# Schedule of the weight-dequantisation pipeline on the Vector engine: unpack, zero-point and scale steps

A Trainium2 kernel in raw Bass, reviewed for correctness before it was run.

## The reference

~~~python
import numpy as np
import jax
import jax.numpy as jnp
def _softmax(x, axis=-1):
    return jax.nn.softmax(x, axis=axis)
def _gelu(x):
    return jax.nn.gelu(x, approximate=True)
def _silu(x):
    return jax.nn.silu(x)
def _sigmoid(x):
    return jax.nn.sigmoid(x)
def _layernorm(x, axis=-1, eps=1e-05):
    m = jnp.mean(x, axis=axis, keepdims=True)
    v = jnp.var(x, axis=axis, keepdims=True)
    return (x - m) / jnp.sqrt(v + eps)
def _scatter_add(tgt, idx, src, axis=0):
    return tgt.at[idx].add(src)
def _segment_sum(src, seg, n):
    return jax.ops.segment_sum(src, seg, n)
kernel_name = 'mk_xattn_ffn_d1_seqx_r8_d8fa98'
def setup_inputs(seed: int=0):
    np.random.seed(seed)
    _w = jnp.asarray
    def _rec_inputs():
        import jax
        import jax.numpy as jnp
        _rk = jax.random.key(seed)
        x = 7.22e-05 + 1 * jax.random.normal(jax.random.fold_in(_rk, 1), (32, 64, 512), jnp.float32)
        _lenS = 64 - jax.random.randint(jax.random.fold_in(_rk, 7), (32,), 0, max(1, 64 // 4) + 1, jnp.int32)
        _lenS2 = 64 - jax.random.randint(jax.random.fold_in(_rk, 8), (32,), 0, max(1, 64 // 4) + 1, jnp.int32)
        _ctx_4096P = jax.random.normal(jax.random.fold_in(_rk, 11), (32, 16, 512), jnp.float32)
        _ctx_4096c = jax.random.dirichlet(jax.random.fold_in(_rk, 511), 0.3 * jnp.ones((16,), jnp.float32), (32, 64))
        _ctx_4096t = jnp.einsum('bsk,bkd->bsd', _ctx_4096c, _ctx_4096P)
        _ctx_4096t = _ctx_4096t * jax.lax.rsqrt(jnp.mean(jnp.square(_ctx_4096t)) + 1e-12) * 0.953939
        ctx_4096 = 4.13588e-05 + 0.999923 * (_ctx_4096t + 0.3 * jax.random.normal(jax.random.fold_in(_rk, 611), (32, 64, 512), jnp.float32))
        return (x, ctx_4096)
    x, ctx_4096 = _rec_inputs()
    def _L0_xattn_setup():
        import jax, jax.numpy as jnp
        import numpy as np
        import math
        D_MODEL = 128
        NHEAD = 16
        MAX_SUP = 4
        DK = D_MODEL // NHEAD
        DM = D_MODEL * MAX_SUP
        B, S = (2, 128)
        key = jax.random.key(seed)
        ks = jax.random.split(key, 12)
        std = 0.02
        inp = {'q': jax.random.normal(ks[0], (B, S, DM), jnp.float32), 'k': jax.random.normal(ks[1], (B, S, DM), jnp.float32), 'v': jax.random.normal(ks[2], (B, S, DM), jnp.float32), 'Wq': jax.random.normal(ks[3], (DM, DM), jnp.float32) * std, 'bq': jnp.zeros((DM,), jnp.float32), 'Wk': jax.random.normal(ks[4], (DM, DM), jnp.float32) * std, 'bk': jnp.zeros((DM,), jnp.float32), 'Wv': jax.random.normal(ks[5], (DM, DM), jnp.float32) * std, 'bv': jnp.zeros((DM,), jnp.float32), 'interference': jax.random.normal(ks[6], (NHEAD, MAX_SUP, MAX_SUP), jnp.float32), 'amp': jnp.ones((1,), jnp.float32), 'Wo': jax.random.normal(ks[7], (DM, DM), jnp.float32) * std, 'bo': jnp.zeros((DM,), jnp.float32)}
        return inp
    _L0_xattn_all = _L0_xattn_setup()
    _L0_xattn_in = {k: v for k, v in _L0_xattn_all.items() if k in ('Wq', 'bq', 'Wk', 'bk', 'Wv', 'bv', 'interference', 'amp', 'Wo', 'bo')}
    del _L0_xattn_all
    def _L0_ffn_setup():
        import jax, jax.numpy as jnp
        import numpy as np
        HIDDEN = 512
        INTER = 1376
        GROUP = 128
        B, S = (4, 256)
        NIB = jnp.uint32(15)
        def _pack_rows(nib):
            r = nib.reshape(-1, 8, nib.shape[-1])
            shifts = (jnp.arange(8, dtype=jnp.uint32) * 4)[None, :, None]
            return jnp.sum(r << shifts, axis=1, dtype=jnp.uint32)
        def _pack_cols(nib):
            r = nib.reshape(nib.shape[0], -1, 8)
            shifts = (jnp.arange(8, dtype=jnp.uint32) * 4)[None, None, :]
            return jnp.sum(r << shifts, axis=2, dtype=jnp.uint32)
        def _dequant(qw, qz, sc, g_idx):
            shifts = jnp.arange(8, dtype=jnp.uint32) * 4
            wq = qw[:, None, :] >> shifts[None, :, None] & NIB
            wq = wq.reshape(-1, qw.shape[1]).astype(jnp.float32)
            zq = qz[:, :, None] >> shifts[None, None, :] & NIB
            zq = zq.reshape(qz.shape[0], -1).astype(jnp.float32) + 1.0
            return sc[g_idx] * (wq - zq[g_idx])
        key = jax.random.key(seed)
        ks = jax.random.split(key, 7)
        n_groups = HIDDEN // GROUP
        n_groups_d = INTER // GROUP
        x = jax.random.normal(ks[0], (B, S, HIDDEN), jnp.float32)
        nib_w_gu = jax.random.randint(ks[1], (HIDDEN, 2 * INTER), 0, 16).astype(jnp.uint32)
        nib_z_gu = jax.random.randint(ks[2], (n_groups, 2 * INTER), 0, 15).astype(jnp.uint32)
        qweight_gu = _pack_rows(nib_w_gu)
        qzeros_gu = _pack_cols(nib_z_gu)
        scales_gu = jax.random.uniform(ks[3], (n_groups, 2 * INTER), jnp.float32, 0.005, 0.02)
        g_idx_gu = jnp.arange(HIDDEN, dtype=jnp.int32) // GROUP
        nib_w_d = jax.random.randint(ks[4], (INTER, HIDDEN), 0, 16).astype(jnp.uint32)
        nib_z_d = jax.random.randint(ks[5], (n_groups_d, HIDDEN), 0, 15).astype(jnp.uint32)
        qweight_down = _pack_rows(nib_w_d)
        qzeros_down = _pack_cols(nib_z_d)
        scales_down = jax.random.uniform(ks[6], (n_groups_d, HIDDEN), jnp.float32, 0.005, 0.02)
        g_idx_down = jnp.arange(INTER, dtype=jnp.int32) // GROUP
        return {'x': x, 'qweight_gu': qweight_gu, 'qzeros_gu': qzeros_gu, 'scales_gu': scales_gu, 'g_idx_gu': g_idx_gu, 'qweight_down': qweight_down, 'qzeros_down': qzeros_down, 'scales_down': scales_down, 'g_idx_down': g_idx_down}
    _L0_ffn_all = _L0_ffn_setup()
    _L0_ffn_in = {k: v for k, v in _L0_ffn_all.items() if k in ('qweight_gu', 'qzeros_gu', 'scales_gu', 'g_idx_gu', 'qweight_down', 'qzeros_down', 'scales_down', 'g_idx_down')}
    del _L0_ffn_all
    return {'x': x, 'ctx_4096': ctx_4096, 'L0_xattn_Wq': _L0_xattn_in['Wq'], 'L0_xattn_bq': _L0_xattn_in['bq'], 'L0_xattn_Wk': _L0_xattn_in['Wk'], 'L0_xattn_bk': _L0_xattn_in['bk'], 'L0_xattn_Wv': _L0_xattn_in['Wv'], 'L0_xattn_bv': _L0_xattn_in['bv'], 'L0_xattn_interference': _L0_xattn_in['interference'], 'L0_xattn_amp': _L0_xattn_in['amp'], 'L0_xattn_Wo': _L0_xattn_in['Wo'], 'L0_xattn_bo': _L0_xattn_in['bo'], 'L0_ffn_qweight_gu': _L0_ffn_in['qweight_gu'], 'L0_ffn_qzeros_gu': _L0_ffn_in['qzeros_gu'], 'L0_ffn_scales_gu': _L0_ffn_in['scales_gu'], 'L0_ffn_g_idx_gu': _L0_ffn_in['g_idx_gu'], 'L0_ffn_qweight_down': _L0_ffn_in['qweight_down'], 'L0_ffn_qzeros_down': _L0_ffn_in['qzeros_down'], 'L0_ffn_scales_down': _L0_ffn_in['scales_down'], 'L0_ffn_g_idx_down': _L0_ffn_in['g_idx_down']}
def reference(x, ctx_4096, L0_xattn_Wq, L0_xattn_bq, L0_xattn_Wk, L0_xattn_bk, L0_xattn_Wv, L0_xattn_bv, L0_xattn_interference, L0_xattn_amp, L0_xattn_Wo, L0_xattn_bo, L0_ffn_qweight_gu, L0_ffn_qzeros_gu, L0_ffn_scales_gu, L0_ffn_g_idx_gu, L0_ffn_qweight_down, L0_ffn_qzeros_down, L0_ffn_scales_down, L0_ffn_g_idx_down):
    import jax
    import jax.numpy as jnp
    def _L0_xattn_ref(q, k, v, Wq, bq, Wk, bk, Wv, bv, interference, amp, Wo, bo):
        import jax, jax.numpy as jnp
        import numpy as np
        import math
        D_MODEL = 128
        NHEAD = 16
        MAX_SUP = 4
        DK = D_MODEL // NHEAD
        DM = D_MODEL * MAX_SUP
        B, S = (2, 128)
        b, s, dm = q.shape
        H, M = (interference.shape[0], interference.shape[1])
        dk = dm // (H * M)
        def proj(x, W, bias):
            y = x @ W.T + bias
            y = y.reshape(b, s, H, dk, M)
            return jnp.transpose(y, (0, 2, 1, 3, 4))
        qh = proj(q, Wq, bq)
        kh = proj(k, Wk, bk)
        vh = proj(v, Wv, bv)
        def interfere(x):
            return x + 0.1 * amp[0] * jnp.einsum('bhsdi,hij->bhsdj', x, interference)
        qh, kh, vh = (interfere(qh), interfere(kh), interfere(vh))
        scores = jnp.einsum('bhqdm,bhkdm->bhqkm', qh, kh) / math.sqrt(dk)
        weights = jax.nn.softmax(scores, axis=3)
        out = jnp.einsum('bhqkm,bhkdm->bhqdm', weights, vh)
        out = jnp.transpose(out, (0, 2, 1, 3, 4)).reshape(b, s, dm)
        return out @ Wo.T + bo
    def _L0_ffn_ref(x, qweight_gu, qzeros_gu, scales_gu, g_idx_gu, qweight_down, qzeros_down, scales_down, g_idx_down):
        import jax, jax.numpy as jnp
        import numpy as np
        HIDDEN = 512
        INTER = 1376
        GROUP = 128
        B, S = (4, 256)
        NIB = jnp.uint32(15)
        def _pack_rows(nib):
            r = nib.reshape(-1, 8, nib.shape[-1])
            shifts = (jnp.arange(8, dtype=jnp.uint32) * 4)[None, :, None]
            return jnp.sum(r << shifts, axis=1, dtype=jnp.uint32)
        def _pack_cols(nib):
            r = nib.reshape(nib.shape[0], -1, 8)
            shifts = (jnp.arange(8, dtype=jnp.uint32) * 4)[None, None, :]
            return jnp.sum(r << shifts, axis=2, dtype=jnp.uint32)
        def _dequant(qw, qz, sc, g_idx):
            shifts = jnp.arange(8, dtype=jnp.uint32) * 4
            wq = qw[:, None, :] >> shifts[None, :, None] & NIB
            wq = wq.reshape(-1, qw.shape[1]).astype(jnp.float32)
            zq = qz[:, :, None] >> shifts[None, None, :] & NIB
            zq = zq.reshape(qz.shape[0], -1).astype(jnp.float32) + 1.0
            return sc[g_idx] * (wq - zq[g_idx])
        w_gu = _dequant(qweight_gu, qzeros_gu, scales_gu, g_idx_gu)
        inter = jnp.einsum('bsh,hf->bsf', x, w_gu)
        gate, up = (inter[..., :INTER], inter[..., INTER:])
        h = jax.nn.silu(gate) * up
        w_d = _dequant(qweight_down, qzeros_down, scales_down, g_idx_down)
        return jnp.einsum('bsf,fh->bsh', h, w_d)
    x = x + _L0_xattn_ref(_layernorm(x, axis=-1), ctx_4096, ctx_4096, L0_xattn_Wq, L0_xattn_bq, L0_xattn_Wk, L0_xattn_bk, L0_xattn_Wv, L0_xattn_bv, L0_xattn_interference, L0_xattn_amp, L0_xattn_Wo, L0_xattn_bo)
    x = x + _L0_ffn_ref(_layernorm(x, axis=-1), L0_ffn_qweight_gu, L0_ffn_qzeros_gu, L0_ffn_scales_gu, L0_ffn_g_idx_gu, L0_ffn_qweight_down, L0_ffn_qzeros_down, L0_ffn_scales_down, L0_ffn_g_idx_down)
    return x
_drawn_inputs = setup_inputs
def setup_inputs(seed=0):
    import zlib
    import numpy as np
    out = dict(_drawn_inputs(seed))
    spreads = {'L0_xattn_bq': (0.0, 0.8),
     'L0_xattn_bk': (0.0, 0.8),
     'L0_xattn_bv': (0.0, 0.1),
     'L0_xattn_bo': (0.0, 0.1)}
    factors = {'L0_xattn_Wq': 4.326, 'L0_xattn_Wk': 4.162}
    for name, (base, spread) in spreads.items():
        noise = np.random.default_rng([zlib.crc32(name.encode()), seed]).standard_normal(out[name].shape)
        drawn = base * np.exp(spread * noise) if base else spread * noise
        out[name] = jnp.asarray(drawn.astype(out[name].dtype))
    for name, factor in factors.items():
        out[name] = (out[name] * factor).astype(out[name].dtype)
    return out
~~~

## The kernel before

This version deadlocked:

~~~text
DeadlockException: Deadlock detected!
simulate(): machine quiescent with 43 timeline(s) still parked — deadlock:
  core 0 I-105: parked on SemWait { wait: SyncWait { sync_type: semaphore, id: 154, ant_name: Some("d_int"), wait_mode: sem_ge_imm, wait_value: Some(6), wait_reg: None }, receive_overhead_ns: 0 }
  core 0 I-353: parked on DeviceAcquire { device: Engine { engine: PE, component: WAIT_STAGE }, role: OTHER, parts: DeviceParts { mask: 65535, mode: 0 } }
  core 0 I-353: parked on SemWait { wait: SyncWait { sync_type: semaphore, id: 161, ant_name: Some("d_w"), wait_mode: sem_ge_imm, wait_value: Some(1), wait_reg: None }, receive_overhead_ns: 29 }
  core 0 I-355: parked on DeviceAcquire { device: Engine { engine: PE, component: WAIT_STAGE }, role: OTHER, parts: DeviceParts { mask: 65535, mode: 0 } }
  core 0 I-357: parked on DeviceAcquire { device: Engine { engine: PE, component: WAIT_STAGE }, role: OTHER, parts: DeviceParts { mask: 65535, mode: 0 } }
  core 0 I-359: parked on DeviceAcquire { device: Engine { engine: PE, component: WAIT_STAGE }, role: OTHER, parts: DeviceParts { mask: 65535, mode: 0 } }
  core 0 I-361: parked on DeviceAcquire { device: Engine { engine: PE, component: WAIT_STAGE }, role: OTHER, parts: DeviceParts { mask: 65535, mode: 0 } }
  core 0 I-363: parked on DeviceAcquire { device: Engine { engine: PE, component: WAIT_STAGE }, role: OTHER, parts: DeviceParts { mask: 65535, mode: 0 } }
[cut]
~~~

Parts that the change does not touch are left out, as marked.

~~~python
import math
from contextlib import ExitStack
import concourse.bass as bass
from concourse import mybir
P = 128
F32 = mybir.dt.float32
F16 = mybir.dt.float16
BF16 = mybir.dt.bfloat16
I32 = mybir.dt.int32
U32 = mybir.dt.uint32
ALU = mybir.AluOpType
ACT = mybir.ActivationFunctionType
AX_X = mybir.AxisListType.X
ABSMAX = bass.bass_isa.ReduceOp.absmax
BATCH, SEQ, DM = 32, 64, 512
HEADS, SUP, DK = 16, 4, 8
INTER, GROUPS_GU, GROUPS_D = 1376, 4, 10
EPS = 1e-5
KB = DM // P
TOK = 256
TILES = TOK // P
NCHUNK = BATCH * SEQ // TOK
NB = TOK // SEQ
SLOTS = NB * HEADS // 4
FB = (INTER + P - 1) // P
UNITS = (FB + 1) // 2
VROW = 36
VCOLS = 2 * DK + 1
PAIR = 2 * KB * 2 * VCOLS
LN_SCALE = 64.0
P_SCALE = 4096.0
TOP = 14
PASSES = ((0, 0), (0, 1), (1, 0))
T_ORDER = ["x2T0", "x2T1", "cT0", "cT1", "xT0", "xT1", "oT0", "oT1"]
T_LAST = [n for n in T_ORDER if n[0] not in "cx" or n[:2] == "x2"]
T_USES = len(T_ORDER)
T_BEFORE = 2
EXTRAS = ((("cT0",), ("cT1",)), ((), ()), (("xT0",), ("xT1",)), (("oT0",), ()))
FFN_UNITS = 12 * 2 * FB + 2 * 2 * 3 * FB
PRE, EACH, TAIL = (24, 24), (24, 6, 18, 24), (12, 16, 14, 18)
BUDGET = list(PRE) + list(EACH) * NB + list(TAIL)
SLICES = len(BUDGET)
ENDS = [sum(BUDGET[:k + 1]) for k in range(SLICES)]
assert ENDS[-1] == FFN_UNITS
IN_BATCH = [[len(PRE) + len(EACH) * b + j for j in range(len(EACH))] for b in range(NB)]
AT_TAIL = [len(PRE) + len(EACH) * NB + j for j in range(len(TAIL))]
WORDER = (1, 2, 0, 3)
GU_COLS = [(h * INTER + c0, n) for h in range(2) for c0, n in ((0, 512), (512, 512), (1024, INTER - 1024))]
PIECES = [[(kb, False, c0, n) for c0, n in GU_COLS[3 * h:3 * h + 3]] for kb in range(KB) for h in range(2)]
PIECES += [[(fb, True, 0, DM) for fb in range(f0, min(f0 + 2, FB))] for f0 in range(0, FB, 2)]
DQ_UNITS = [(i, unit) for i, piece in enumerate(PIECES) for unit in piece]
ND = len(DQ_UNITS)
PARTS = 3
TICKS = ND + 5
PLACES = ["scales", "w0", "w1", "keys", "values"]
TICKS_AT = {"scales": 6, "w0": 6, "w1": 8, "keys": 10, "values": 10}
# ... lines 57 to 66 left out
def build(nc, x, ctx_in, Wq, bq, Wk, bk, Wv, bv, interference, amp, Wo, bo,
          qw_gu, qz_gu, sc_gu, gi_gu, qw_d, qz_d, sc_d, gi_d, out):
    with ExitStack() as stack:
        def sb(name, shape, dt):
            return stack.enter_context(nc.sbuf_tensor(name, shape, dt))
        def sem(name):
            return stack.enter_context(nc.semaphore(name))
        WT = sb("WT", [P, 4, 2, KB, DM], F16)
        WGU = sb("WGU", [P, 2, KB, 2 * INTER], F16)
        WD = sb("WD", [P, 2, FB, DM], F16)
# ... lines 77 to 145 left out
        PIECE = INTER * 4
# ... lines 147 to 166 left out
        SCW, ZW = 2 * INTER * GROUPS_GU // P, 2 * INTER // 64
# ... lines 168 to 172 left out
        bank = [stack.enter_context(nc.psum_tensor(f"bank{i}", [P, 512], F32)) for i in range(8)]
        AB, JB, GB, UB = bank[0:4], bank[4:6], bank[6], bank[7]
        MX = maxima[:, 0, 0:11]
        MR = maxima[:, 1, 0:11]
        BD = small[:, 20:31]
        PW = small[:, 31:42]
        SC = small[:, 42:53]
        IV = small[:, 53:64]
        KQ, KK, KV, KSM, KWO, KTANH, KH, KY = (small[:, 64 + i:65 + i] for i in range(8))
        T1, T2, T3, T4 = (small[:, 72 + i:73 + i] for i in range(4))
        MASK = small[:, 76:80]
        AMP = small[:, 80:81]
        NHALF = small[:, 82:83]
        BQR = small[:, 84:92]
        MXC = small[:, 92:92 + NCHUNK]
        KMASK = small[:, 104:108]
        BMASK = small[:, 108:124].rearrange("p (w v k) -> p w v k", w=2, v=2)
        MXQ, MRQ, BDQ, SCQ = (small[:, 124 + 2 * i:126 + 2 * i] for i in range(4))
        GM = small[:, 100:101]
        KEY = small[:, 101:102]
        LIFT = small[:, 102:103]
        S = {n: sem(n) for n in (
# ... lines 195 to 630 left out
        G_AT, U_AT, D_AT = ffn_slots()
# ... lines 632 to 768 left out
                act_hi(e, -1, "xT0"), act_hi(e, -1, "xT1")
            act_qk(e, c, 4 if first else 2, 0, 0)
            act_qk(e, c, 5 if first else 3, 0, 1)
            act_slot(e, c, 0, first)
            if not first:
                act_v_hi(e, c)
            act_slot(e, c, 1, first)
            for b in range(NB):
                slot = IN_BATCH[b]
                if b:
                    act_p_hi(e, c, 4 * b - 2)
                    act_p_hi(e, c, 4 * b - 1)
                act_slot(e, c, slot[0], first)
                act_copy_max(e, c, b)
                for name in EXTRAS[b][0]:
                    if name in (T_LAST if last else T_ORDER):
                        act_hi(e, c, name)
                act_slot(e, c, slot[1], first)
                act_exp(e, c, 4 * b)
                act_exp(e, c, 4 * b + 1)
                act_exp(e, c, 4 * b + 2)
                act_exp(e, c, 4 * b + 3)
                act_slot(e, c, slot[2], first)
                act_p_hi(e, c, 4 * b)
                act_p_hi(e, c, 4 * b + 1)
                for name in EXTRAS[b][1]:
                    if name in (T_LAST if last else T_ORDER):
                        act_hi(e, c, name)
                act_slot(e, c, slot[3], first)
            act_p_hi(e, c, SLOTS - 2)
            act_p_hi(e, c, SLOTS - 1)
            for k in AT_TAIL[:3]:
                act_slot(e, c, k, first)
            act_hi(e, c, "oT1")
            act_slot(e, c, AT_TAIL[3], first)
            if not first:
                act_ffn(e, c - 1, SLICES)
        n_setup = [0]
        def link(e, ins):
            n_setup[0] += 1
            ins.then_inc(S["dve_setup"], 1)
            e.wait_ge(S["dve_setup"], n_setup[0])
        def dve_setup(e):
            e.memset(MX, 0.0)
            e.memset(MXQ, 0.0)
            link(e, e.memset(NHALF, -0.5))
            e.wait_ge(S["pool_iv"], 1)
            e.tensor_scalar(smalli[:, 5:6], smalli[:, 0:1], 31, None, ALU.bitwise_and)
            e.tensor_scalar(smalli[:, 1:2], smalli[:, 0:1], 7, 2, ALU.bitwise_and, ALU.logical_shift_left)
            e.tensor_scalar(smalli[:, 2:3], smalli[:, 0:1], 3, 1, ALU.logical_shift_right, ALU.bitwise_and)
            e.tensor_scalar(smalli[:, 3:4], smalli[:, 0:1], 4, 1, ALU.logical_shift_right, ALU.bitwise_and)
            e.tensor_scalar(smalli[:, 6:7], smalli[:, 0:1], 5, 2, ALU.logical_shift_right, ALU.logical_shift_left)
            link(e, e.tensor_scalar(smalli[:, 4:5], smalli[:, 0:1], 3, None, ALU.bitwise_and))
            e.tensor_copy(GM, smalli[:, 5:6]).then_inc(S["gm_ready"], 1)
            e.tensor_scalar(smalli[:, 7:8], smalli[:, 0:1], 7, None, ALU.bitwise_and)
            e.wait_ge(S["gm_ready"], 1)
            link(e, e.tensor_scalar(LIFT, GM, 8.0, 100.0, ALU.is_ge, ALU.mult))
            link(e, e.tensor_tensor(KEY, smalli[:, 7:8], LIFT, ALU.add))
            e.wait_ge(S["jrow_ready"], 1)
            e.tensor_scalar(sel[:, :, :].rearrange("p i n -> p (i n)"), pring[:, 0, :], KEY, None,
                            ALU.is_equal).then_inc(S["sel_ready"], 1)
            e.memset(nmf[:, :, :], 0.0)
            for k in range(2):
                for v in range(2):
                    e.tensor_scalar(MASK[:, 2 * k + v:2 * k + v + 1], smalli[:, 2 + k:3 + k], float(v), None, ALU.is_equal)
            link(e, e.tensor_copy(T1, smalli[:, 4:5]))
            e.tensor_scalar(eye4, eye4, T1, None, ALU.is_equal)
            link(e, e.tensor_tensor(T3, smalli[:, 6:7], T1, ALU.add))
            link(e, e.tensor_scalar(own, own, T3, None, ALU.is_equal))
            e.wait_ge(S["const_loaded"], 16 * 5)
            link(e, e.tensor_tensor(inter_own.rearrange("p (g j n) -> p g j n", g=KB, j=SUP),
                                    ap(inter_all, 0, P, 0, [(64, KB), (1, SUP), (SUP, 16)]),
                                    ap(own, 0, P, 0, [(0, KB), (0, SUP), (1, 16)]), ALU.mult))
            link(e, e.tensor_reduce(iv, inter_own.rearrange("p (n k) -> p n k", k=16), AX_X, ALU.add))
            link(e, e.tensor_scalar(T2, AMP, 0.1, None, ALU.mult))
            for g in range(KB):
                link(e, e.scalar_tensor_tensor(iv[:, 4 * g:4 * g + 4], iv[:, 4 * g:4 * g + 4], T2, eye4, ALU.mult, ALU.add))
            e.wait_ge(S["pool_const"], 2)
            for g in range(KB):
                ins = e.tensor_tensor(tmat[:, g, :].rearrange("p (a m d) -> p a m d", a=4, m=4),
                                      maskm.rearrange("p (a m d) -> p a m d", a=4, m=4),
                                      ap(iv, 0, P, 4 * g, [(0, 4), (1, 4), (0, 8)]), ALU.mult)
            ins.then_inc(S["t_ready"], 1)
            for g in range(KB):
                ins = e.tensor_copy(bvx[:, g * P:(g + 1) * P], ap(bv_row, 0, P, g, [(0, P)]))
            ins.then_inc(S["t_ready"], 1)
            e.tensor_reduce(MX[:, 10:11], iv, AX_X, ALU.max, apply_absolute_value=True)
            dve_tables(e)
            dve_zeros_d(e)
            for i in range(4):
                w = WORDER[i]
                e.wait_ge(S[f"w_loaded{w}"], 16)
                e.tensor_reduce(MX[:, w:w + 1], wraw[w], mybir.AxisListType.XY, ALU.max, apply_absolute_value=True).then_inc(S["wmax_done"], 1)
                if i == 1:
                    e.wait_ge(S["bias_evicted"], 1)
                    e.tensor_reduce(MX[:, 5:6], bqk[:, 0, :], AX_X, ALU.max, apply_absolute_value=True)
                    e.tensor_reduce(MX[:, 6:7], bqk[:, 1, :], AX_X, ALU.max, apply_absolute_value=True)
                    e.tensor_reduce(MX[:, 7:8], bv_row[:, :], AX_X, ALU.max, apply_absolute_value=True)
            dve_hot_gu(e)
            for c in range(NCHUNK):
                e.wait_ge(S[f"ctxm_loaded{c}"], 16)
                ins = e.tensor_reduce(MXC[:, c:c + 1], cmax_st[:, c], AX_X, ALU.max, apply_absolute_value=True)
            link(e, ins)
            e.tensor_copy(MX[:, 8:10], MXQ)
            e.tensor_reduce(MX[:, 4:5], MXC, AX_X, ALU.max).then_inc(S["max_ready"], 1)
            e.wait_ge(S["x_loaded"], 16)
            for t in range(TILES):
                ln_stats(e, "x", 0, t, xin[:, t, :])
            e.wait_ge(S["max_all"], 1)
            e.tensor_copy(BD[:, 3:5], MR[:, 3:5])
            e.tensor_scalar(BD[:, 5:7], MR[:, 8:10], 16.0, None, ALU.mult)
            e.tensor_scalar(T1, MR[:, 4:5], float(DM), None, ALU.mult)
            link(e, e.tensor_scalar(BD[:, 0:3], MR[:, 0:3], MR[:, 10:11], float(SUP), ALU.mult, ALU.mult))
            e.scalar_tensor_tensor(BD[:, 7:8], BD[:, 0:1], float(DM), MR[:, 5:6], ALU.mult, ALU.add)
            e.scalar_tensor_tensor(BD[:, 8:9], BD[:, 1:2], T1, MR[:, 6:7], ALU.mult, ALU.add)
            e.scalar_tensor_tensor(BD[:, 9:10], BD[:, 2:3], T1, MR[:, 7:8], ALU.mult, ALU.add)
            link(e, e.tensor_scalar(T2, BD[:, 5:6], float(DM), None, ALU.mult))
            link(e, e.tensor_tensor(BD[:, 10:11], T2, T2, ALU.mult))
            link(e, e.tensor_scalar(BD, BD, 1e-30, None, ALU.max))
            link(e, e.tensor_scalar(PW.bitcast(I32), BD.bitcast(I32), 0x7F800000, None, ALU.bitwise_and))
            link(e, e.tensor_scalar(SC.bitcast(I32), PW.bitcast(I32), -1.0, float((254 + TOP) << 23), ALU.mult, ALU.add))
            link(e, e.tensor_scalar(IV.bitcast(I32), PW.bitcast(I32), float(-(TOP << 23)), None, ALU.add))
            sc = lambda i: SC[:, i:i + 1]
            inv = lambda i: IV[:, i:i + 1]
            products = [(KQ, [sc(7), inv(0)], 1.0 / LN_SCALE), (KK, [sc(8), inv(1), inv(4)], 1.0),
                        (KV, [sc(9), inv(2), inv(4)], 1.0), (KSM, [inv(7), inv(8)], DK ** -0.5),
                        (KWO, [inv(9), inv(3)], 1.0), (KTANH, [inv(5)], 0.5 / LN_SCALE),
                        (KH, [inv(5), inv(5), sc(10)], 0.5 / LN_SCALE ** 2), (KY, [inv(10), inv(6)], 1.0)]
            for level in range(3):
                for dst, terms, factor in products:
                    if level == 0:
                        ins = e.tensor_scalar(dst, terms[0], factor, None, ALU.mult)
                    elif level < len(terms):
                        ins = e.tensor_scalar(dst, dst, terms[level], None, ALU.mult)
                if level == 0:
                    e.tensor_scalar(bqk[:, 0, :], bqk[:, 0, :], sc(7), None, ALU.mult)
                    ins = e.tensor_scalar(bqk[:, 1, :], bqk[:, 1, :], sc(8), None, ALU.mult)
                link(e, ins)
            for w, kw in enumerate((KQ, KK)):
                for v in range(2):
                    mk = MASK[:, 2 * w + v:2 * w + v + 1]
                    e.tensor_tensor(KMASK[:, 2 * w + v:2 * w + v + 1], kw, mk, ALU.mult)
                    e.tensor_scalar(BMASK[:, w, v, :], bqk[:, w, :], mk, None, ALU.mult)
            link(e, e.memset(LIFT, math.log(P_SCALE)))
            e.tensor_scalar(bv_row[:, :], bv_row[:, :], sc(9), None, ALU.mult).then_inc(S["scale_ready"], 1)
            dve_ticks(e, "scales")
            dve_wlo(e, 0)
            dve_lo(e, -1, "cT0"), dve_lo(e, -1, "cT1")
            dve_ticks(e, "w0")
            dve_hot_d(e)
            dve_wlo(e, 1)
            dve_ticks(e, "w1")
            e.wait_ge(S["fold_done"], 4)
            for t in range(TILES):
                e.memset(vsb[:, t, :, :, 16:18], 1.0)
                ins = e.memset(vsb[:, t, :, :, 34:36], 0.0)
            link(e, ins)
        def dve_wlo(e, i):
            w = WORDER[i]
            e.wait_ge(S["whi_done"], i + 1)
            e.scalar_tensor_tensor(WT[:, w, 1], wraw[w], SC[:, w:w + 1], WT[:, w, 0], ALU.mult, ALU.subtract).then_inc(S["wlo_done"], 1)
        def dve_tables(e):
            e.wait_ge(S["pool_const"], 1)
            e.tensor_copy(ident16[:, :], ident[:, :]).then_inc(S["ident16_ready"], 1)
            e.wait_ge(S["scw_loaded"], 16)
            e.tensor_reduce(MXQ[:, 0:1], scw, AX_X, ALU.max, apply_absolute_value=True)
            link(e, e.tensor_copy(sc3w[:, 0, :], scw))
            link(e, e.tensor_tensor(restw, scw, sc3w[:, 0, :], ALU.subtract))
            link(e, e.tensor_copy(sc3w[:, 1, :], restw))
            e.tensor_tensor(sc3w[:, 2, :], restw, sc3w[:, 1, :], ALU.subtract).then_inc(S["wide_ready"], 1)
            e.wait_ge(S["zw_loaded"], 16)
            for k in range(8):
                ins = e.tensor_scalar(ap(zintw, 0, 32, k, [(8, ZW)]), zraww[0:32, :], 4 * k, 15,
                                      ALU.logical_shift_right, ALU.bitwise_and)
            link(e, ins)
            e.tensor_scalar(zw[0:32, :], zintw[0:32, :], -1.0, -1.0, ALU.mult, ALU.add).then_inc(S["zwide_ready"], 1)
            e.wait_ge(S["sc_loaded"], 16 * PARTS)
            e.tensor_reduce(MXQ[0:GROUPS_D, 1:2], scd[0:GROUPS_D, :], AX_X, ALU.max, apply_absolute_value=True).then_inc(S["maxq_ready"], 1)
        def dve_hot_gu(e):
            e.wait_ge(S["gi_loaded"], 16)
            h, g, raw = hot_fg[0:96, :], hot_gg[0:96, :], gidx_gu[0:96, :].bitcast(I32)
            link(e, e.tensor_copy(h, raw))
            link(e, e.tensor_scalar(g, h, 0.0, float(GROUPS_GU), ALU.is_lt, ALU.mult))
            link(e, e.tensor_tensor(h, h, g, ALU.add))
            link(e, e.tensor_scalar(h, h, 0.0, float(GROUPS_GU - 1), ALU.max, ALU.min))
            e.tensor_scalar(hot_gu[0:96, :], h, GM[0:96], None, ALU.is_equal).then_inc(S["hot_ready"], 1)
            e.wait_ge(S["maxq_all"], 1)
            link(e, e.tensor_scalar(BDQ, MRQ, 16.0, 1e-30, ALU.mult, ALU.max))
            link(e, e.tensor_scalar(BDQ.bitcast(I32), BDQ.bitcast(I32), 0x7F800000, None, ALU.bitwise_and))
            e.tensor_scalar(SCQ.bitcast(I32), BDQ.bitcast(I32), -1.0, float((254 + TOP) << 23), ALU.mult, ALU.add).then_inc(S["scq_ready"], 1)
        def dve_hot_d(e):
            h, g = hot_f[0:96, :], gidx_d[0:96, :]
            e.wait_ge(S["gid_loaded"], 16)
            link(e, e.tensor_copy(h, g.bitcast(I32)))
            link(e, e.tensor_scalar(g, h, 0.0, float(GROUPS_D), ALU.is_lt, ALU.mult))
            link(e, e.tensor_tensor(h, h, g, ALU.add))
            link(e, e.tensor_scalar(h, h, 0.0, float(GROUPS_D - 1), ALU.max, ALU.min))
            e.tensor_scalar(hot_d[0:96, :], h, GM[0:96], None, ALU.is_equal).then_inc(S["hotd_ready"], 1)
        def dve_ticks(e, place):
            for n in ticks(place):
                dve_dequant_sub(e, n - 3)
                dve_dequant_int(e, n)
                dve_dequant_w(e, n - 3)
        def dve_zeros_d(e):
            e.wait_ge(S["z_loaded"], 16)
            for k in range(8):
                ins = e.tensor_scalar(ap(zint_d, 0, GROUPS_D, k, [(8, DM // 8)]), zraw_d[0:GROUPS_D, :], 4 * k, 15,
                                      ALU.logical_shift_right, ALU.bitwise_and)
            link(e, ins)
            e.tensor_scalar(z_d[0:GROUPS_D, 0:DM], zint_d[0:GROUPS_D, 0:DM], -1.0, -1.0, ALU.mult, ALU.add).then_inc(S["zd_ready"], 1)
        def dve_dequant_int(e, n):
            if not 0 <= n < ND:
                return
            i, (blk, down, c0, cols) = DQ_UNITS[n]
            m = width(blk) if down else P
            if n == units_before(i):
                earlier = sum(piece_loads(k) for k in range(i % 2, i + 1, 2))
                e.wait_ge(S[f"qw_loaded{i % 2}"], 16 * earlier)
            reached(e, S["d_sub" if on_vector(n) else "d_conv"], n // 2)
            at_col = (blk % 2) * DM if down else c0 % INTER
            e.tensor_scalar(wint[n % 2][0:m, 0:cols], qw_st[i % 2][0:m, at_col:at_col + cols],
                            smalli[0:m, 1:2].bitcast(U32), 15,
                            ALU.logical_shift_right, ALU.bitwise_and).then_inc(S["d_int"], 1)
        def dve_dequant_sub(e, n):
            if not 0 <= n < ND or not on_vector(n):
                return
            _, (blk, down, c0, cols) = DQ_UNITS[n]
            m = width(blk) if down else P
            e.wait_ge(S["d_zeros"], n // 2 + 1)
            reached(e, S["d_lo"], n - 3)
            e.scalar_tensor_tensor(dq[n % 4][0:m, 0:cols], wint[n % 2][0:m, 0:cols], 1.0,
                                   dq_banks(n)[0][0:m, 0:cols], ALU.mult, ALU.add).then_inc(S["d_sub"], 1)
        def dve_dequant_w(e, n):
            if not 0 <= n < ND:
                return
            _, (blk, down, c0, cols) = DQ_UNITS[n]
            m = width(blk) if down else P
            w = dq[n % 4][0:m, 0:cols]
            if on_vector(n):
                e.wait_ge(S["d_sub"], n // 2 + 1)
                e.wait_ge(S["d_scale"], n + 1)
                e.scalar_tensor_tensor(w, w, SCQ[0:m, 1:2] if down else SCQ[0:m, 0:1],
                                       dq_banks(n)[1][0:m, 0:cols], ALU.mult, ALU.mult).then_inc(S["d_w"], 1)
                return
            e.wait_ge(S["d_scaled"], n // 2 + 1)
            e.wait_ge(S["d_scale"], n + 1)
            e.tensor_tensor(w, w, dq_banks(n)[1][0:m, 0:cols], ALU.mult).then_inc(S["d_w"], 1)
        def ln_stats(e, which, c, t, src):
            k, step = t + (2 if which == "y" else 0), S[f"ln{which}_step"]
            e.bn_stats(stats[:, k, :], src).then_inc(step, 1)
            e.wait_ge(step, 4 * c + 2 * t + 1)
            e.memset(T4, 0.0)
            e.bn_aggr(mv[:, k, :], stats[:, k, :]).then_inc(step, 1)
            e.wait_ge(step, 4 * c + 2 * t + 2)
            e.tensor_scalar(vareps[:, k:k + 1], mv[:, k, 1:2], EPS, LN_SCALE ** -2, ALU.add, ALU.mult).then_inc(S[f"ln{which}_var"], 1)
        def ln_apply(e, which, c, t, src, done):
            k = t + (2 if which == "y" else 0)
            e.wait_ge(S[f"ln{which}_rstd"], 2 * c + t + 1)
            e.tensor_scalar(xln[:, t, :], src, mv[:, k, 0:1], rstd[:, k:k + 1], ALU.subtract, ALU.mult).then_inc(done, 1)
        def dve_mask(e, c, n, w, G):
            e.wait_ge(S["qk_evicted"], 4 * c + n + 1)
            dst = (qm, km)[w][:, :, 8 * G:8 * G + 8]
            src = pring[:, G, :].rearrange("p (n t) -> p n t", n=8)
            for v in range(2):
                mk = MASK[:, 2 * w + v:2 * w + v + 1]
                ins = e.scalar_tensor_tensor(dst[:, 1, :, v, :], src, mk, dst[:, 0, :, v, :], ALU.mult, ALU.subtract)
            ins.then_inc(S["qm_ready"], 1)
        def dve_o(e, c, p):
            b, a, k = p // 2, 2 * (p % 2), p % 2
            e.wait_ge(S["pv_done"], SLOTS * c + 2 * p + 2)
            e.reciprocal(rinv[:, k, :], ap(JB[0], 0, P, VCOLS - 1, [(VCOLS, 16)])).then_inc(S["o_step"], 1)
            e.wait_ge(S["o_step"], SLOTS // 2 * c + p + 1)
            if p in (0, 4) and not (isinstance(c, int) and c == 0):
                e.wait_ge(S["tr_done"], t_at(c - 1, f"oT{p // 4}"))
            for j in range(2):
                ins = e.tensor_tensor(ap(obuf, 64 * j, 64, 256 * b + 64 * a, [(16, 8), (8, 2), (1, DK)]),
                                      ap(JB[0], 64 * j, 64, DK * j, [(2 * VCOLS, 8), (VCOLS, 2), (1, DK)]),
                                      ap(rinv, 64 * j, 64, 16 * k, [(2, 8), (1, 2), (0, DK)]), ALU.mult)
            ins.then_inc(S["o_ready"], 1)
        def dve_ffn(e, f, slot):
            for u in range(UNITS):
                blocks = min(2, FB - 2 * u)
                m, cols = width(2 * u), blocks * TOK
                hb = hbuf[0:m, u % 2, 0:cols]
                if G_AT[u] == slot:
                    e.wait_ge(S["tanh_done"], UNITS * f + u + 1)
                    e.scalar_tensor_tensor(hb, hb, 1.0, GB[0:m, 0:cols], ALU.add, ALU.mult).then_inc(S["g_freed"], 1)
                if U_AT[u] == slot:
                    e.wait_ge(S["u_done"], UNITS * f + u + 1)
                    e.wait_ge(S["g_freed"], UNITS * f + u + 1)
                    e.scalar_tensor_tensor(hb, hb, KH[0:m], UB[0:m, 0:cols], ALU.mult, ALU.mult).then_inc(S["h_ready"], 1)
            for t in range(TILES):
                if D_AT[t] == slot:
                    e.wait_ge(S["d_done"], 2 * f + t + 1)
                    if is_last(f):
                        e.wait_ge(S[f"y_stored{t}"], 16 * f)
                    e.scalar_tensor_tensor(yout[:, t, :], (GB, UB)[t][:, :], KY, x2[:, t, :], ALU.mult, ALU.add).then_inc(S["y_ready"], 1)
        def dve_slot(e, c, k, first):
            if not first:
                dve_ffn(e, c - 1, k)
        def dve_max(e, c, s):
            a = s % 4
            e.wait_ge(S["s_done"], SLOTS * c + s + 1)
            e.tensor_reduce(nmf[:, a, 0:8], AB[a][:, :].rearrange("p (n k) -> p n k", n=8), AX_X, ALU.max,
                            negate=True).then_inc(S["max_done"], 1)
        def dve_stats_next(e, c):
            e.wait_ge(S["x_loaded"], 16 * (c + 2))
            for t in range(TILES):
                ln_stats(e, "x", c + 1, t, xin[:, t, :])
        def dve_apply_next(e, c, first):
            for t in range(TILES):
                e.wait_ge(S["tr_done"], t_at(-1, f"xT{t}") if first else t_at(c, f"x2T{t}"))
                ln_apply(e, "x", c + 1, t, xin[:, t, :], S["xln_ready"])
        def dve_v(e, c, t, turn):
            e.wait_ge(S["proj_done"], 6 * c + turn)
            reached(e, S["p_lo"], SLOTS * c - 1 + t)
            e.scalar_tensor_tensor(pring[:, 2 + t, :], AB[2 + t][:, :], KV, bv_row[:, :], ALU.mult, ALU.add).then_inc(S["v_evicted"], 1)
        def dve_v_lo(e, c):
            for t in range(TILES):
                e.wait_ge(S["v_hi"], 2 * c + t + 1)
                e.tensor_tensor(ap(vsb[:, t], 0, P, 18, [(VROW, HEADS), (HEADS * VROW, 2), (1, 16)]),
                                pring[:, 2 + t, :].rearrange("p (h q n) -> p h q n", h=HEADS, q=2),
                                ap(vsb[:, t], 0, P, 0, [(VROW, HEADS), (HEADS * VROW, 2), (1, 16)]), ALU.subtract).then_inc(S["v_lo"], 1)
        def dve_chunk(e, c, first=False, last=False):
            if first:
                for t in range(TILES):
                    ln_apply(e, "x", c, t, xin[:, t, :], S["xln_ready"])
            dve_mask(e, c, 0, 1, 0)
            if first:
                dve_wlo(e, 2)
                dve_ticks(e, "keys")
            else:
                dve_lo(e, c, "x2T0"), dve_lo(e, c, "x2T1")
            dve_mask(e, c, 1, 1, 1)
            if first:
                dve_wlo(e, 3)
                dve_v(e, c, 0, 3), dve_v(e, c, 1, 4)
                dve_v_lo(e, c)
                dve_ticks(e, "values")
                dve_lo(e, -1, "xT0"), dve_lo(e, -1, "xT1")
            dve_mask(e, c, 2, 0, 0)
            if not first:
                dve_v(e, c, 0, 5)
            dve_mask(e, c, 3, 0, 1)
            if not first:
                dve_v(e, c, 1, 6)
            dve_slot(e, c, 0, first)
            if not first:
                dve_v_lo(e, c)
            dve_slot(e, c, 1, first)
            for b in range(NB):
                slot = IN_BATCH[b]
                for a in range(4):
                    dve_max(e, c, 4 * b + a)
                dve_slot(e, c, slot[0], first)
                if b:
                    dve_o(e, c, 2 * b - 2)
                for name in EXTRAS[b][0]:
                    if name in (T_LAST if last else T_ORDER):
                        dve_lo(e, c, name)
                dve_slot(e, c, slot[1], first)
                if b:
                    dve_o(e, c, 2 * b - 1)
                dve_slot(e, c, slot[2], first)
                for name in EXTRAS[b][1]:
                    if name in (T_LAST if last else T_ORDER):
                        dve_lo(e, c, name)
                if b == 0 and not last:
                    dve_stats_next(e, c)
                if b == 1 and not last:
                    dve_apply_next(e, c, first)
                dve_slot(e, c, slot[3], first)
            dve_slot(e, c, AT_TAIL[0], first)
            dve_o(e, c, SLOTS // 2 - 2)
            dve_slot(e, c, AT_TAIL[1], first)
            dve_o(e, c, SLOTS // 2 - 1)
            dve_slot(e, c, AT_TAIL[2], first)
            dve_lo(e, c, "oT1")
            dve_slot(e, c, AT_TAIL[3], first)
            if first:
                e.memset(T4, 0.0).then_inc(S["y_ready"], 2)
            for t in range(TILES):
                e.wait_ge(S["wo_done"], 2 * c + t + 1)
                e.wait_ge(S["xres_ready"], 2 * c + t + 1)
                e.scalar_tensor_tensor(x2[:, t, :], JB[t][:, :], KWO, xres[:, t, :], ALU.mult, ALU.add).then_inc(S["x2_part"], 1)
                e.wait_ge(S["x2_part"], 2 * c + t + 1)
                ln_stats(e, "y", c, t, x2[:, t, :])
            for t in range(TILES):
                if last:
                    e.wait_ge(S["tr_done"], t_at(c - 1, f"xT{t}"))
                else:
                    e.wait_ge(S["tr_done"], t_at(c, f"xT{t}"))
                ln_apply(e, "y", c, t, x2[:, t, :], S["x2ln_ready"])
        def pool_link(e, ins):
            n_pool[0] += 1
            ins.then_inc(S["pool_setup"], 1)
            e.wait_ge(S["pool_setup"], n_pool[0])
        n_pool = [0]
        def pool_setup(e):
            e.iota(smalli[:, 0:1], [[0, 1]], base=0, channel_multiplier=1)
            e.iota(own, [[1, 16]], base=0, channel_multiplier=0, allow_small_or_imprecise_dtypes=True)
# ... lines 1170 to 1322 left out
_INS = ["x", "ctx_4096", "L0_xattn_Wq", "L0_xattn_bq", "L0_xattn_Wk", "L0_xattn_bk", "L0_xattn_Wv", "L0_xattn_bv",
# ... lines 1324 to 1326 left out
def kernel(**inputs):
# ... lines 1328 to 1332 left out
    for name in _INS:
        a = np.ascontiguousarray(inputs[name])
        arrays[f"in_{name}"] = a
        args.append(nc.dram_tensor(f"in_{name}", a.shape, mybir.dt.from_np(a.dtype), kind="ExternalInput").ap())
    out = nc.dram_tensor("out_y", (BATCH, SEQ, DM), F32, kind="ExternalOutput").ap()
# ... lines 1338 to 1341 left out
~~~

## The change

The 4-bit FFN weights are dequantised in 35 units, software-pipelined over ticks. The Vector engine unpacks nibbles into a two-slot integer ring. For half the units it also adds the zero point from PSUM; the other half take a conversion path on other engines. It then multiplies by the group scale. The change runs the Vector zero-point step two ticks behind the unpack instead of three, so that a slot of `wint` is released before the unpack that overwrites it.

~~~diff
--- before.py
+++ after.py
@@ -965,9 +965,9 @@
             link(e, e.tensor_scalar(h, h, 0.0, float(GROUPS_D - 1), ALU.max, ALU.min))
             e.tensor_scalar(hot_d[0:96, :], h, GM[0:96], None, ALU.is_equal).then_inc(S["hotd_ready"], 1)
         def dve_ticks(e, place):
             for n in ticks(place):
-                dve_dequant_sub(e, n - 3)
+                dve_dequant_sub(e, n - 2)
                 dve_dequant_int(e, n)
                 dve_dequant_w(e, n - 3)
         def dve_zeros_d(e):
             e.wait_ge(S["z_loaded"], 16)
~~~

## The check

The check is the build for the chip, then a run in the instruction-level simulator with its race detector on. The run must end, and the outputs must be finite and agree with the reference within bounds. The ways it can end:

A. it passes
B. a data race: two accesses to the same memory (SBUF, PSUM or DRAM) that nothing orders, a PSUM bank conflict among them
C. a semaphore race: a wait that different increments can meet, or an increment or clear that is not ordered with a wait and can change what the wait sees
D. deadlock or hang: instructions wait on each other for ever, whether the build finds the cycle, the simulator stops, or the run times out
E. NaN or inf turns up in an output or on the way
F. wrong values: finite, but they differ from the reference by more than the check allows
G. a read of memory that was never written or still holds another tile's data, or an access out of bounds
H. the build refuses the kernel: no space, an operand or instruction that the hardware rules do not allow, or a check of the builder such as low-precision accumulation
I. the chip stops the program with an error

## The review, before the run

**The old deadlock.** `dve_dequant_int(n)` waits `reached(e, S["d_sub" if on_vector(n) else "d_conv"], n // 2)`. The `n//2` counts imply that one unit of each pair is on the Vector engine. For a Vector unit the wait therefore means that the zero-point step of unit n-2 is done.

The old tick n ran sub(n-3), int(n), w(n-3). That put sub(n-2) one tick after the int that waited for it, on the same in-order queue.

If odd units are on Vector, the queue stops at int(3) with `d_int` = 3 and `d_w` = 0. This matches PE parked on `d_w` >= 1. It also matches a waiter on `d_int` >= 6, probably the load of piece 3, since pieces 0 and 1 hold six units.

**The new order.**
- Tick 3 is sub(1), int(3), w(0). sub(1) raises `d_sub` to 1, so int(3) passes.
- Tick 5 is sub(3), int(5), w(2), with `d_sub` = 2. The self-wait is closed for every n.
- w(n) for a Vector unit needs `d_sub` >= n//2+1. sub(n) runs at tick n+2 and w(n) at n+3, so this holds.

**The `dq[n % 4]` ring.** sub(m) waits `d_lo` >= m-3, which covers lo(m-4). Its producer w(m-4) ran at tick m-1, and sub(m) is at m+2. One tick of slack was lost, but no cycle appears.

**Cross-engine cycles.** sub(m) now precedes w(m-1). PE must therefore issue zeros(m) before anything that waits for w(m-1).
- With two scale banks, scale(m+1) waits for w(m-1). Unit-by-unit PE order is safe; scale running a unit ahead of zeros would deadlock.
- At the end of "scales" (ticks 0 to 5), sub(3) needs zeros(3). PE must emit it no later than that place, or without depending on later Vector work.
- The PE code is hidden, so some deadlock risk stays.

**Read after write on `wint`.** This place deserves the least trust. sub(m) reads `wint[n % 2][0:m, 0:cols]`, which int(m) wrote on the same engine. Its only waits are `e.wait_ge(S["d_zeros"], n // 2 + 1)` and the `d_lo` wait. Nothing waits for `d_int` >= m+1.

The Trainium skill's VectorE page says the drain between Vector operations does not make a same-engine read after write safe, and that a semaphore does. The same page reports that one intervening operation also cured it on silicon. A detector that reasons from semaphores need not credit that.

The rest of the visible Vector code waits on each such dependency. Examples are `link`, `gm_ready`, `o_step`, `x2_part`, and `d_sub` before w. `gm_ready` is waited even with another instruction in between.

Indirect cover was looked for:
- For m >= 3, int(m) precedes w(m-3) on the queue. If PE waits `d_w` >= m-2 for scale(m-1) and then issues zeros(m), `d_zeros` carries the ordering.
- For m = 1 there is no earlier w. The sequence is int(0), int(1), int(2), sub(1). int(2) waits `d_conv` >= 1, which needs only int(0). Zeros(1) has no visible reason to depend on int(1).

So int(1) → sub(1) rests on program order with one instruction between. The old run stopped before any sub executed, so the detector never judged this pair.

**Checked and found safe.**
- Tick count: ND = 24 + 11 = 35, and 6+6+8+10+10 = 40 = ND+5, so every unit drains.
- Write after read on `wint`: the `d_sub` or `d_conv` wait covers it.
- `SCQ` and the shift column: both are written in setup, with later links behind them.
- Shapes, dtypes and arithmetic are untouched by the edit, so numerics should not move.
- No new allocation or operand form, so the build should accept it.

**Chances.** A 34%, B 42%, C 2%, D 14%, E 1%, F 4%, G 1%, H 1%, I 1%.

Forecast: B.

## The result

The version failed with a data race.

~~~text
RaceCondition: Single-core race (core 0)
READ(arena) without proper synchronization with prior op WRITE(arena) which is DVE instruction #142, but this READ is only synchronized with DVE instructions through #141.
Prior Instruction I-7178 : DVE TensorScalarPtr out=[dt.uint32@arena_set+24128:[[29600, 128], [1, 512]]] in=[dt.uint32@arena_set+21376:[[29600, 128], [1, 512]], dt.uint32@smalli_set+1:[[8, 128], [1, 1]], 15] op0=AluOpType.logical_shift_right reverse0=False op1=AluOpType.bitwise_and reverse1=False apply_transpose=False is_tensor_scalar_addr=False is_scalar_tensor_tensor=False is_tensor_tensor_scan=False negate_second_output=False  update:S[d_int]++1
Current Instruction I-7182 : DVE TensorScalarPtr wait:S[d_zeros]>=1 out=[dt.float32@arena_set+25664:[[29600, 128], [1, 512]]] in=[dt.uint32@arena_set+24128:[[29600, 128], [1, 512]], 1, dt.float32@bank6_set:[[512, 128], [1, 512]]] op0=AluOpType.mult reverse0=False op1=AluOpType.add reverse1=False apply_transpose=False is_tensor_scalar_addr=False is_scalar_tensor_tensor=True is_tensor_tensor_scan=False negate_second_output=False  update:S[d_sub]++1
~~~

## The repair

A later version passed the same check. Against the failing version:

~~~diff
--- before.py
+++ after.py
@@ -988,18 +988,19 @@
             at_col = (blk % 2) * DM if down else c0 % INTER
             e.tensor_scalar(wint[n % 2][0:m, 0:cols], qw_st[i % 2][0:m, at_col:at_col + cols],
                             smalli[0:m, 1:2].bitcast(U32), 15,
                             ALU.logical_shift_right, ALU.bitwise_and).then_inc(S["d_int"], 1)
         def dve_dequant_sub(e, n):
             if not 0 <= n < ND or not on_vector(n):
                 return
             _, (blk, down, c0, cols) = DQ_UNITS[n]
             m = width(blk) if down else P
+            e.wait_ge(S["d_int"], n + 1)
             e.wait_ge(S["d_zeros"], n // 2 + 1)
             reached(e, S["d_lo"], n - 3)
             e.scalar_tensor_tensor(dq[n % 4][0:m, 0:cols], wint[n % 2][0:m, 0:cols], 1.0,
                                    dq_banks(n)[0][0:m, 0:cols], ALU.mult, ALU.add).then_inc(S["d_sub"], 1)
         def dve_dequant_w(e, n):
             if not 0 <= n < ND:
                 return
             _, (blk, down, c0, cols) = DQ_UNITS[n]
             m = width(blk) if down else P
~~~

## Why

**Where the read sits.** `dve_dequant_int(n)` writes `wint[n % 2]` and ends in `.then_inc(S["d_int"], 1)`. `dve_dequant_sub(n)` reads the same slot on the same engine. Its waits are `e.wait_ge(S["d_zeros"], n // 2 + 1)` and `reached(e, S["d_lo"], n - 3)`. The first orders the PSUM operand. The second concerns the reuse of the `dq` slot. Neither names the completion of the unpack.

**The tool's two instructions.** I-7178 is a shift and an AND, writes uint32 at `arena_set+24128` and updates `S[d_int]++1`: an unpack. I-7182 reads `arena_set+24128` and `bank6_set`, is printed with the one wait `S[d_zeros]>=1` and updates `S[d_sub]++1`: a zero-point step. Program order on the Vector engine puts the unpack first. The detector does not count that as synchronisation, and reports the read ordered only "through #141" while the write is #142.

**Which unit.** The wait value gives `n // 2 + 1 = 1`, so n is 0 or 1. The body of `on_vector` is left out above. For n = 1 the queue runs int(0), int(1), int(2), sub(1). int(2) waits `d_conv` >= 1, and the conversion of unit 0 needs int(0). That would give knowledge through int(0) and not int(1), which fits #141 and #142. This is an inference. For n = 0 the missing wait is the same.

**What the schedule edit did.** It did not create the hole. Under the old order the queue stops before any zero-point step: at int(3) if odd units are on the Vector engine, at int(2) if even ones are. Moving the step to `n - 2` let the first one run, and its unordered read then met the detector.

**The repair.** The one added line, `e.wait_ge(S["d_int"], n + 1)`, removes the fault. In the code shown, only the unpack steps increment `d_int`, one per unit and in order, so the value n + 1 means that int(n) is complete. The wait cannot block on its own queue: int(n) is issued at tick n and sub(n) at tick n + 2. It is a real completion wait on the producer, so it cures the race and does not merely quiet the check. The diff has no other changed line. The `n - 2` schedule stays and passes.

**Not settled.** The check stopped at the first race. Whether later Vector units were already ordered through `d_w`, the Tensor engine and `d_zeros` depends on code left out above. The repair waits for every Vector unit, so it does not answer that.

## On a chip

The Trainium skill's VectorE page says the drain between Vector operations does not make a same-engine read after write safe, and reports stale reads on trn2 when no semaphore stood between consecutive operations. The page also reports that one intervening Vector operation removed the effect, and in code order one unpack stands between this write and this read. Harm on a chip is therefore possible in principle but not shown here; no run on hardware appears above.

## The review in hindsight

The review was right. The deciding step was to list the waits of `dve_dequant_sub` against its operands and find that "Nothing waits for `d_int` >= m+1", instead of trusting the order of one queue.

It then looked for indirect cover, and found it conceivable for m >= 3 but with no visible source for m = 1. The tool's `S[d_zeros]>=1` allows only unit 0 or 1. If it is unit 1, as inferred above, the report falls where the review said cover was lacking. It also noted that the deadlocked run had never executed a zero-point step, so that run said nothing in favour of this read.

Its 34% for a pass is fair while the Tensor engine code and `on_vector` are hidden. No real flaw stands out.

## What to carry to other kernels

When an edit removes a deadlock, treat the instructions behind the old stopping point as unchecked: the earlier run gave no verdict on them. For each one, match every operand to a wait or an explicit drain that implies its producer has finished, including, on the Vector engine, a producer on the same engine. The detector here did not accept program order on the Vector engine, and the VectorE page says the drain between operations does not make such a read safe. Check the first one or two units of a pipeline by hand, because waits that might order later units indirectly have no earlier unit to lean on there.
